# A change to a kernel

A Trainium2 kernel in raw Bass. Each change is traced through the code before it is run; then its result is given, and at the end why.

## The inputs

From the reference program:

~~~python
kernel_name = 'mk_gnn_ffn_d1_gnn_r8_cb85c2'
~~~

The reference program's inputs, by name, type and shape:

~~~text
x: float32 [384, 1024]
src: int32 [6144]
dst: int32 [6144]
edge_type_5: int32 [6144]
L0_gnn_edge_type_weights: float32 [4]
L0_gnn_wq: float32 [1024, 1024]
L0_gnn_bq: float32 [1024]
L0_gnn_wk: float32 [1024, 1024]
L0_gnn_bk: float32 [1024]
L0_gnn_wv: float32 [1024, 1024]
L0_gnn_bv: float32 [1024]
L0_gnn_wiq: float32 [1024, 1024]
L0_gnn_biq: float32 [1024]
L0_gnn_wik: float32 [1024, 1024]
L0_gnn_bik: float32 [1024]
L0_gnn_wiv: float32 [1024, 1024]
L0_gnn_biv: float32 [1024]
L0_gnn_wo: float32 [1024, 1024]
L0_gnn_bo: float32 [1024]
L0_ffn_q_w: float32 [1024, 1024]
L0_ffn_k_w: float32 [1024, 1024]
L0_ffn_v_w: float32 [64, 1024, 128]
L0_ffn_o_w: float32 [64, 128, 1024]
L0_ffn_sel_v_w: float32 [64, 1024]
L0_ffn_sel_o_w: float32 [64, 1024]
L0_ffn_route_scale: float32 [1]
~~~

## The kernel

This version passes the check below. Parts that the changes do not touch are left out, as marked.

~~~python
import concourse.bass as bass
from concourse import mybir
from contextlib import ExitStack
P = 128
N = 384
NT = N // P
D = 1024
KT = D // P
HALF = D // 2
EDGES = 6144
CHUNKS = EDGES // P
GD = 64
# ... lines 13 to 20 left out
RING = 3
U_PAIR = 3 * PAIRS
U_WO = U_PAIR + 3 * PAIRS
U_ROUTER = U_WO + 8
U_HEAD = U_ROUTER + 1
# ... lines 26 to 52 left out
R = {name: U_HEAD + n for n, name in enumerate(ring_order())}
assert U_ROUTER % RING == 2
LN_BANKS = (6, 7, 3, 4, 5, 0)
WO_BANKS = ((3, 4, 5), (0, 1, 2))
LN_STEPS = 2 * NT
RF = 2
# ... lines 59 to 66 left out
def q_bank(h):
    return 3 if h == 1 else 1
# ... lines 69 to 80 left out
def borrowed(h, n):
    return (R["q", h + 2] if h + 2 < FH else R["d", 0]) + n
class Tally:
    def __init__(self, sem):
        self.sem, self.n, self.turns = sem, 0, 0
# ... lines 86 to 88 left out
    def value(self):
        return self.turns + self.n
    def enter(self, turn, per_turn):
        self.start, self.per_turn = self.n, per_turn
        self.turns = turn * per_turn
    def leave(self, turns):
        assert self.n - self.start == self.per_turn, (self.n - self.start, self.per_turn)
        self.n, self.turns = self.start + self.per_turn * turns, 0
def gnn_switch_kernel(nc, x_in, units, biases, bo, edge_type_weights, route_scale, edge_cols, src_row, dst_row, out):
# ... lines 98 to 101 left out
    with ctx:
        def sb(name, shape, dt):
            return ctx.enter_context(nc.sbuf_tensor(name, shape, dt))
        def sem(name):
            return ctx.enter_context(nc.semaphore(name))
        w_raw = sb("w_raw", [P, RING, D], fp32)
        w_hi = sb("w_hi", [P, RING, D], f32r)
        w_lo = sb("w_lo", [P, RING, D], f32r)
        hT_hi, hT_lo = sb("hT_hi", [P, KT, N], f32r), sb("hT_lo", [P, KT, N], f32r)
        large = sb("large", [P, 6 * KT * N], f32r)
        qT_hi, qT_lo, kT_hi, kT_lo, vT_hi, vT_lo = (
            large[:, a * KT * N:(a + 1) * KT * N].rearrange("p (k n) -> p k n", k=KT) for a in range(6))
        oT_hi, oT_lo = hT_hi, hT_lo
# ... lines 115 to 132 left out
        scratch = sb("scratch", [P, 6144], fp32)
        normed = scratch[:, 3072:6144].rearrange("p (t d) -> p t d", t=NT)
        rows = scratch[:, 0:2 * PIECE * P].bitcast(int32).rearrange("p (a n) -> p a n", a=2)
        keys = scratch[:, 1536:1536 + PIECE * P]
        same = scratch[:, 3072:3072 + PIECE * (PIECE + 1) * P // 4].bitcast(bf16)
        later = scratch[:, 2304:2304 + PIECE * P]
        picked = scratch[:, 5424:5424 + 4 * CHUNKS].rearrange("p (k c) -> p k c", k=4)
        S = scratch[:, 0:6 * N].rearrange("p (t n) -> p t n", t=6)
        v2T = scratch[:, 5760:5760 + N]
        route = scratch[:, 0:3072].rearrange("p (a g e) -> p a g e", a=8, e=FE)
        F = scratch[:, 3072:3072 + NT * N].rearrange("p (t n) -> p t n", t=NT)
        gated_rows = scratch[:, 4224:4992].rearrange("p (k t d) -> p k t d", k=2, t=NT)
        gated = scratch[:, 4224:4992].rearrange("p (b n) -> p b n", b=2)
        context = scratch[:, 4992:4992 + N]
        v_sum = scratch[:, 5376:5376 + N].rearrange("p (t d) -> p t d", t=NT)
        y_rows = [scratch[:, a * D:(a + 1) * D] for a in range(4)]
        slots = scratch[:, 0:SLOTS * P].rearrange("p (a d) -> p a d", a=SLOTS)
        best = scratch[:, 5760:6048].rearrange("p (a g) -> p a g", a=6)
        tile_of = scratch[:, 6048:6096]
        place_of = scratch[:, 6096:6144]
# ... lines 153 to 155 left out
        bias = sb("bias", [P, 6, KT], fp32)
        edge = sb("edge", [P, 3, CHUNKS], int32)
        key = sb("key", [P, CHUNKS], fp32)
        dup = scratch[:, 4416:4416 + CHUNKS]
# ... lines 160 to 163 left out
        weight = scratch[:, 4480:4480 + CHUNKS]
# ... lines 165 to 193 left out
        bank = [ctx.enter_context(nc.psum_tensor(f"bank{i}", [P, 512], fp32)) for i in range(8)]
# ... lines 195 to 199 left out
        hi_ready, unit_used = sem("hi_ready"), sem("unit_used")
        lo_ready = [sem(f"lo_ready{s}") for s in range(RING)]
        x0_landed = sem("x0_landed")
        x_landed = [sem(f"x_landed{t}") for t in range(NT)]
        consts_landed, bo_landed = sem("consts_landed"), sem("bo_landed")
        pool_consts, pool_step, dve_consts = sem("pool_consts"), sem("pool_step"), sem("dve_consts")
        var_ready, rstd_ready, normed_ready = sem("var_ready"), sem("rstd_ready"), sem("normed_ready")
        normed_T, hT_hi_done, hT_lo_done = sem("normed_T"), sem("hT_hi_done"), sem("hT_lo_done")
        tile_done, act_warm, last_normed = sem("tile_done"), sem("act_warm"), sem("last_normed")
        qkv_hi_done, qkv_lo_done = sem("qkv_hi_done"), sem("qkv_lo_done")
        rows_landed, keys_made = sem("rows_landed"), sem("keys_made")
        diagonal_ready, no_edge_landed = sem("diagonal_ready"), sem("no_edge_landed")
        weights_ready, cells_ready = sem("weights_ready"), sem("cells_ready")
        edge_landed, edges_landed, mask_landed = sem("edge_landed"), sem("edges_landed"), sem("mask_landed")
        etw_abs_ready, etw_exp, etw_exp1, etw_log = (sem("etw_abs_ready"), sem("etw_exp"), sem("etw_exp1"),
                                                     sem("etw_log"))
        v2_cleared, dve_step = sem("v2_cleared"), sem("dve_step")
        q2_hi_done, q2_lo_done, k2_hi_done, k2_lo_done = (sem("q2_hi_done"), sem("q2_lo_done"), sem("k2_hi_done"),
                                                          sem("k2_lo_done"))
        v2T_ready, v2_back, v2_hi_done, v2_lo_done = (sem("v2T_ready"), sem("v2_back"), sem("v2_hi_done"),
                                                      sem("v2_lo_done"))
        scores_done, max_ready, exp_done, norm_done = (sem("scores_done"), sem("max_ready"), sem("exp_done"),
                                                       sem("norm_done"))
        probs_T, pT_hi_done, pT_lo_done = sem("probs_T"), sem("pT_hi_done"), sem("pT_lo_done")
        pair_out = sem("pair_out")
        oT_hi_done, oT_lo_done, bo_added = sem("oT_hi_done"), sem("oT_lo_done"), sem("bo_added")
        router_exp, gates_ready = sem("router_exp"), sem("gates_ready")
        ffn_consts, zeros_ready, zeros_landed = sem("ffn_consts"), sem("zeros_ready"), sem("zeros_landed")
        chosen_ready, ranks_done, ranks_copied = sem("chosen_ready"), sem("ranks_done"), sem("ranks_copied")
        slots_known = sem("slots_known")
        context_T, gated_rows_ready = sem("context_T"), sem("gated_rows_ready")
        gated_rows_landed, slots_landed = sem("gated_rows_landed"), sem("slots_landed")
        hots_ready, rows_found, rows_known = sem("hots_ready"), sem("rows_found"), sem("rows_known")
        slots_T, gcT_hi_done, gcT_lo_done = sem("slots_T"), sem("gcT_hi_done"), sem("gcT_lo_done")
        y_done, y_act, y_dve = sem("y_done"), sem("y_act"), sem("y_dve")
        y_landed = [sem(f"y_landed{b}") for b in range(STAGES)]
        gated_T, sums_landed, sums_added = sem("gated_T"), [sem(f"sums_landed{t}") for t in range(NT)], sem("sums_added")
        fq_hi_done, fq_lo_done, fk_hi_done, fk_lo_done = (sem("fq_hi_done"), sem("fq_lo_done"), sem("fk_hi_done"),
                                                          sem("fk_lo_done"))
# ... lines 239 to 244 stand in the diff
        o_landed, o_hi_ready, o_lo_ready = [sem(f"o_landed{t}") for t in range(NT)], sem("o_hi_ready"), sem("o_lo_ready")
        x_stored, out_stored = sem("x_stored"), sem("out_stored")
        def out_part(table, n):
            return table[:, n // 2 * 2:n // 2 * 2 + 2, n % 2 * HALF:(n % 2 + 1) * HALF]
        def stage(h, i):
            b = i % STAGES
            if b < 4:
                return y_rows[(b + 3) % 4]
            if b < 6:
                return w_raw[:, borrowed(h, b - 4) % RING, :]
            return x[:, b - 6, :]
        def turned(chunk):
            return bank[5][:, P:2 * P] if chunk == 3 else bank[(7, 6, 7)[chunk]][:]
        def gc_at(table, e):
            return table[e] if e < 2 else table[2][:, e - 2, :]
# ... lines 260 to 265 stand in the diff
        @block.sync
        def _(sp):
            def load_x(t):
                sp.dma_start(x[:, t, :], x_tiles[:, t, :]).then_inc(x_landed[t], 16)
            def load_first(s):
                sp.dma_start(w_raw[:, s, :], units[s]).then_inc(raw_landed[s], 16)
            for f in range(2):
                cols = slice(f * HALF, (f + 1) * HALF)
                sp.dma_start(x[:, 0, cols], x_tiles[:, 0, cols]).then_inc((x0_landed, x_landed[0])[f], 16)
            load_x(1)
            load_x(2)
            load_first(0)
            load_first(1)
            sp.dma_start(rows[:, 0, :], src_row[0].partition_broadcast(P)).then_inc(rows_landed, 16)
            sp.dma_start(rows[:, 1, :], dst_row[0].partition_broadcast(P)).then_inc(rows_landed, 16)
            load_first(2)
            sp.dma_start(bo_row, bo.partition_broadcast(P)).then_inc(bo_landed, 16)
            sp.wait_ge(pool_consts, 3)
            for t, others in enumerate((slice(1, 3), slice(0, 3, 2), slice(0, 2))):
                sp.dma_start(mask_blocks[:, t, others, :],
                             no_edge.unsqueeze(1).to_broadcast([P, 2, P])).then_inc(no_edge_landed, 16)
            with sp.Fori(1, U_PAIR // RING) as turn:
                for s in range(RING):
                    sp.wait_ge(lo_ready[s], turn)
                    sp.dma_start(w_raw[:, s, :], units[turn * RING + s]).then_inc(raw_landed[s], 16)
            with sp.Fori(U_PAIR // RING, U_PAIR // RING + 4) as turn:
                for s in range(RING):
                    sp.wait_ge(lo_ready[s], turn)
                    sp.dma_start(w_raw[:, s, :], units[turn * RING + s]).then_inc(raw_landed[s], 16)
            sp.wait_ge(zeros_ready, 1)
            sp.dma_start(sums_dram[N:2 * N, :].rearrange("(p r) d -> p (r d)", p=P).rearrange("p (c d) -> p c d", d=P),
                         zeros[:].unsqueeze(1).to_broadcast([P, 3 * KT, P])).then_inc(zeros_landed, 16)
            sp.dma_start(slots_dram.rearrange("(a p) d -> p a d", p=P),
                         zeros[:].unsqueeze(1).to_broadcast([P, SLOTS, P])).then_inc(zeros_landed, 16)
            with sp.Fori(U_PAIR // RING + 4, U_HEAD // RING) as turn:
                for s in range(RING):
                    sp.wait_ge(lo_ready[s], turn)
                    sp.dma_start(w_raw[:, s, :], units[turn * RING + s]).then_inc(raw_landed[s], 16)
            def load_unit(*name):
                r = R[name]
                sp.wait_ge(lo_ready[r % RING], r // RING)
# ... lines 307 to 329 left out
            for i in range(8):
                load_unit("v", 0, i)
                if i == 2:
                    sp.wait_ge(out_added, 2 * NT)
# ... lines 334 to 358 left out
            for f in range(2):
                for t in range(NT):
                    sp.wait_ge(out_added, 2 * NT + NT * f + t + 1)
# ... lines 362 to 365 left out
        def _(pool):
# ... lines 367 to 371 left out
            def rstds_of(turn):
                for t in range(NT):
                    n = turn * NT + t + 1
# ... lines 375 to 377 left out
                    pool.wait_ge(pool_step, 3 + turn + n)
                    pool.tensor_tensor(shift[:, t:t + 1], neg_mean[:, t:t + 1], rstd[:, t:t + 1],
                                       ALU.mult).then_inc(rstd_ready, 1)
            def make_lo(u, s):
                pool.wait_ge(hi_ready, u + 1)
                pool.tensor_tensor(w_lo[:, s, :], w_raw[:, s, :], w_hi[:, s, :].bitcast(fp32),
                                   ALU.subtract).then_inc(lo_ready[s], 1)
# ... lines 385 to 425 left out
            with pool.Fori(U_PAIR // RING + 2, U_HEAD // RING) as turn:
                for s in range(RING):
                    make_lo(turn * RING + s, s)
            rstds_of(1)
            def lo_of(*name):
                r = R[name]
                s = r % RING
                pool.wait_ge(hi_ready, r + 1)
                pool.tensor_tensor(w_lo[:, s, :], w_raw[:, s, :], w_hi[:, s, :].bitcast(fp32),
                                   ALU.subtract).then_inc(lo_ready[s], 1)
# ... lines 436 to 496 left out
        def _(act):
# ... lines 498 to 500 left out
            for dst, src in ((etw[:], edge_type_weights.partition_broadcast(P)), (bias[:], biases),
                             (rs[:], route_scale.partition_broadcast(P))):
                act.dma_start(dst, src).then_inc(consts_landed, 16)
            def hi_at(base, step, per):
                first, turn = base
# ... lines 506 to 508 left out
                act.wait_ge(raw_landed[s], turn * (16 * per // RING) + landed)
                act.wait_ge(unit_used, turn * per + (u - (RING - 1)))
                act.activation(w_hi[:, s, :], w_raw[:, s, :], ACT.Copy).then_inc(hi_ready, 1)
            def hi_fixed(u, fresh=False):
                s = u % RING
                act.wait_ge(raw_landed[s], 16 * (u // RING + 1))
                if not fresh:
                    act.wait_ge(unit_used, u - (RING - 1))
                act.activation(w_hi[:, s, :], w_raw[:, s, :], ACT.Copy).then_inc(hi_ready, 1)
            def normalise(turn, t):
                act.wait_ge(rstd_ready, turn * NT + t + 1)
                act.activation(normed[:, t, :], x[:, t, :], ACT.Identity, scale=rstd[:, t:t + 1],
                               bias=shift[:, t:t + 1]).then_inc(normed_ready, 1)
            def hT_his(turn, t):
                for f in range(2):
                    n = 2 * t + f
                    act.wait_ge(normed_T, turn * LN_STEPS + n + 1)
                    act.activation(hT_hi[:, 4 * f:4 * f + 4, t * P:(t + 1) * P],
                                   bank[LN_BANKS[n]][:].rearrange("p (k n) -> p k n", k=4),
                                   ACT.Copy).then_inc(hT_hi_done, 1)
# ... lines 529 to 534 left out
            hT_his(0, 0)
            hT_his(0, 1)
            hT_his(0, 2)
# ... lines 538 to 546 left out
            with act.Fori(0, PAIRS) as j:
                for i, dst in enumerate((qT_hi, kT_hi, vT_hi)):
                    act.wait_ge(unit_used, j * 3 + i + 1)
                    act.activation(dst[:, j, :], bank[i][:, 0:N], ACT.Identity,
# ... lines 551 to 555 left out
            def q2_hi_of(turn, b):
                act.wait_ge(unit_used, U_PAIR + 1 + turn * 3)
                act.activation(q2_hi[:], bank[6][:, 0:N], ACT.Identity, bias=b).then_inc(q2_hi_done, 1)
            def k2_hi_of(turn, b, at=6):
                act.wait_ge(unit_used, U_PAIR + 2 + turn * 3)
                act.activation(k2_hi[:], bank[at][:, 0:N], ACT.Identity, bias=b).then_inc(k2_hi_done, 1)
            def v2_hi_of(pair):
                act.wait_ge(v2_back, pair + 1)
                act.activation(v2_hi.rearrange("p t (a d) -> p t a d", a=2)[:, :, :, 0:GD],
                               bank[7][:, 0:N].rearrange("p (t a d) -> p t a d", t=NT, a=2),
                               ACT.Copy).then_inc(v2_hi_done, 1)
            def pT_hi_of(pair, head, group=None):
                banks = NT * (head if group is None else group)
                for m in range(NT):
                    act.wait_ge(probs_T, pair * 6 + NT * head + m + 1)
                    act.activation(pT_hi[:, head, m, :], bank[banks + m][:, 0:N], ACT.Copy).then_inc(pT_hi_done, 1)
# ... lines 572 to 575 left out
                    act.activation(S[:, c, :], S[:, c, :], ACT.Exp, bias=neg_mx[:, c:c + 1],
                                   accum_out=row_sum[:, c:c + 1]).then_inc(exp_done, 1)
            def oT_hi_of(pair, at):
                act.wait_ge(pair_out, pair + 1)
                act.activation(oT_hi[:, at, :], bank[7][:, 0:N], ACT.Copy).then_inc(oT_hi_done, 1)
            q2_hi_of(0, bias[:, 3, 0:1])
            hi_fixed(U_PAIR + 3)
            k2_hi_of(0, bias[:, 4, 0:1], 0)
            hi_fixed(U_PAIR + 4)
            act.wait_ge(bo_added, PAIRS)
            act.wait_ge(edges_landed, 16 * CHUNKS)
            act.dma_start(mask8[:], mask_dram.rearrange("(t p n) k -> p t (n k)", t=NT, p=P)).then_inc(mask_landed, 16)
            exp_of(0, 0)
            exp_of(0, 1)
            with act.Fori(1, PAIRS) as j:
                hi_at((U_PAIR, j), 2, 3)
                q2_hi_of(j, bias[:, 3, bass.ds(j, 1)])
                v2_hi_of(j - 1)
                pT_hi_of(j - 1, 0)
                hi_at((U_PAIR, j), 3, 3)
                pT_hi_of(j - 1, 1)
                k2_hi_of(j, bias[:, 4, bass.ds(j, 1)])
                hi_at((U_PAIR, j), 4, 3)
                oT_hi_of(j - 1, j - 1)
                exp_of(j, 0)
                exp_of(j, 1)
            hi_fixed(U_WO + 2)
            pT_hi_of(PAIRS - 1, 0)
            v2_hi_of(PAIRS - 1)
            hi_fixed(U_WO + 3)
            pT_hi_of(PAIRS - 1, 1, 0)
            hi_fixed(U_WO + 4)
            oT_hi_of(PAIRS - 1, PAIRS - 1)
            for u in range(U_WO + 5, U_ROUTER + 1):
                hi_fixed(u)
            normalise(1, 0)
            normalise(1, 1)
# ... lines 613 to 622 stand in the diff
                act.wait_ge(unit_used, need)
                act.activation(dst[:], bank[b][:, 0:N], ACT.Copy).then_inc(done, 1)
            def f_exp_of(head):
                if head > 1:
                    act.wait_ge(y_landed[0], landed(head - 1, 0))
                for t in range(NT):
                    act.wait_ge(f_max, head * NT + t + 1)
                    act.activation(F[:, t, :], bank[SF[t]][:, 0:N], ACT.Exp, bias=neg_mx[:, t:t + 1],
                                   scale=FFN_SCALE, accum_out=row_sum[:, t:t + 1]).then_inc(f_exp, 1)
            def fv_hi_of(head):
                act.wait_ge(v_gated, head * 6 + 6)
                act.activation(v2_hi[:, :, 0:P], v_sum, ACT.Copy).then_inc(fv_hi_done, 1)
            def f_pT_hi_of(head, banks=TF):
                for m in range(NT):
                    act.wait_ge(f_probs_T, head * NT + m + 1)
                    act.activation(pT_hi[:, 0, m, :], bank[banks[m]][:, 0:N], ACT.Copy).then_inc(f_pT_hi, 1)
            def context_of(head):
                act.wait_ge(f_context, head + 1)
                act.activation(context, bank[context_bank(head)][:, 0:N], ACT.Copy).then_inc(context_ready, 1)
            def hi_ring(*name):
                r = R[name]
                s = r % RING
                act.wait_ge(raw_landed[s], 16 * (r // RING + 1))
                act.wait_ge(unit_used, r - (RING - 1))
                act.activation(w_hi[:, s, :], w_raw[:, s, :], ACT.Copy).then_inc(hi_ready, 1)
            def hi_out(h, n):
                act.wait_ge(o_landed[n % NT], 16 * (h * len(range(n % NT, 8, NT)) + n // NT + 1))
                if h:
                    act.wait_ge(y_done, SLOTS * h)
                act.activation(out_part(o_hi, n), x[:, n % NT, :].rearrange("p (k n) -> p k n", k=2),
                               ACT.Copy).then_inc(o_hi_ready, 1)
            def q_hi(h):
                f_hi_of(q2_hi, q_bank(h), fq_hi_done, R["q", h] + 1)
            def k_hi(h):
                f_hi_of(k2_hi, k_bank(h), fk_hi_done, R["k", h] + 1)
            def gcT_hi_of(h, chunk):
                order = (0, 1, 3, 2).index(chunk)
                act.wait_ge(slots_T, 4 * h + order + 1)
                act.activation(gcT_hi[chunk], turned(chunk), ACT.Copy).then_inc(gcT_hi_done, 1)
            def y_out(h, i, f):
                n = h * SLOTS + i
                act.wait_ge(y_done, n + 1)
                if f == 0:
                    if n >= STAGES:
                        act.wait_ge(y_landed[i % STAGES], landed(h, i % STAGES) + 16 * (i // STAGES))
                    if 4 <= i < 6:
                        r = borrowed(h, i - 4)
                        act.wait_ge(lo_ready[r % RING], r // RING + 1)
                act.activation(stage(h, i)[:, f * HALF:(f + 1) * HALF], bank[YF[i % 2][f]][:],
                               ACT.Copy).then_inc(y_act, 1)
            def gc_hi_of(e):
# ... lines 674 to 676 left out
                act.activation(gc_at(gc_his, e), bank[1 + e % 2][:, 0:N], ACT.Copy).then_inc(gc_hi_done, 1)
# ... lines 678 to 728 left out
            def load_sums(n):
# ... lines 730 to 732 left out
                dst = x[:, n, :] if n < NT else y_rows[n - NT]
                act.dma_start(dst, sums_dram[n * P:(n + 1) * P, :]).then_inc(sums_landed[n % NT], 16)
# ... lines 735 to 745 left out
        def _(dve):
# ... lines 747 to 757 left out
            def hT_los(turn, t):
                for f in range(2):
                    n = 2 * t + f
                    dve.wait_ge(hT_hi_done, turn * LN_STEPS + n + 1)
                    to = (slice(None), slice(4 * f, 4 * f + 4), slice(t * P, (t + 1) * P))
                    dve.tensor_tensor(hT_lo[to], bank[LN_BANKS[n]][:].rearrange("p (k n) -> p k n", k=4),
                                      hT_hi[to].bitcast(fp32), ALU.subtract).then_inc(hT_lo_done, 1)
# ... lines 765 to 789 left out
            def make_lo(turn, s):
                dve.wait_ge(hi_ready, turn * RING + (s + 1))
                dve.tensor_tensor(w_lo[:, s, :], w_raw[:, s, :], w_hi[:, s, :].bitcast(fp32),
                                  ALU.subtract).then_inc(lo_ready[s], 1)
# ... lines 794 to 796 left out
            def qkv_lo_of(j, i, dst, hi):
                dve.wait_ge(qkv_hi_done, j * 3 + i + 1)
                dve.scalar_tensor_tensor(dst[:, j, :], bank[i][:, 0:N], bias[:, i, bass.ds(j, 1)],
# ... lines 800 to 860 left out
            def split_lo(dst, src, hi, b, done):
                if b is None:
                    dve.tensor_tensor(dst, src, hi.bitcast(fp32), ALU.subtract).then_inc(done, 1)
                else:
                    dve.scalar_tensor_tensor(dst, src, b, hi.bitcast(fp32), ALU.add, ALU.subtract).then_inc(done, 1)
# ... lines 866 to 887 left out
            def norm_of(pair, head):
                cs = slice(NT * head, NT * head + NT)
# ... lines 890 to 895 left out
            def v2T_of(pair, b):
                dve.wait_ge(unit_used, pair * 3 + (U_PAIR + 3))
# ... lines 898 to 933 left out
            def add_gnn(f, t):
                dve.tensor_tensor(x[:, t, f * HALF:(f + 1) * HALF], bank[WO_BANKS[f][t]][:, 0:HALF],
                                  x[:, t, f * HALF:(f + 1) * HALF], ALU.add).then_inc(out_added, 1)
            dve.wait_ge(unit_used, U_WO + 4)
            for t in range(NT):
                add_gnn(0, t)
            dve.wait_ge(out_added, NT)
            for t in range(NT):
                layer_stats(t, 0)
            for t in range(NT):
                if t < NT - 1:
                    dve.wait_ge(tile_done, t + 1)
                else:
                    dve.wait_ge(unit_used, U_WO + 8)
                add_gnn(1, t)
                dve.wait_ge(out_added, NT + t + 1)
# ... lines 950 to 1066 left out
            def f_lo_of(dst, hi, b, hi_done, lo_done, head):
                dve.wait_ge(hi_done, head + 1)
                split_lo(dst[:], bank[b][:, 0:N], hi[:], None, lo_done)
            def gate_copy(head):
                step.add(dve.tensor_copy(v_gate[:], gates[:, :, bass.ds(head * FE, FE)]))
            def gate_values(head, g, need):
                dve.wait_ge(unit_used, need)
# ... lines 1074 to 1110 left out
            def lo_of(*name):
                r = R[name]
                s = r % RING
                dve.wait_ge(hi_ready, r + 1)
                dve.tensor_tensor(w_lo[:, s, :], w_raw[:, s, :], w_hi[:, s, :].bitcast(fp32),
                                  ALU.subtract).then_inc(lo_ready[s], 1)
# ... lines 1117 to 1120 left out
            def q_lo(h):
                f_lo_of(q2_lo, q2_hi, q_bank(h), fq_hi_done, fq_lo_done, h)
# ... lines 1123 to 1150 left out
            def y_out(h, i):
# ... lines 1152 to 1155 left out
                if 4 <= i < 6:
                    r = borrowed(h, i - 4)
                    dve.wait_ge(lo_ready[r % RING], r // RING + 1)
# ... lines 1159 to 1168 left out
            def add_out_tile(f, t, banks):
                dve.tensor_tensor(x[:, t, f * HALF:(f + 1) * HALF], bank[banks[t]][:, 0:HALF],
                                  x[:, t, f * HALF:(f + 1) * HALF], ALU.add).then_inc(out_added, 1)
            def add_out(f, need, banks):
                dve.wait_ge(unit_used, need)
# ... lines 1174 to 1179 left out
            gate_values(0, 0, R["v", 0, 3] + 1)
# ... lines 1181 to 1183 left out
            gate_values(0, 1, R["v", 0, 7] + 1)
            f_pT_lo_of(0)
            fv_lo_of(0)
            for h in range(1, FH):
# ... lines 1188 to 1205 left out
                gate_values(h, 0, R["v", h, 3] + 1)
# ... lines 1207 to 1214 left out
                gate_values(h, 1, R["v", h, 7] + 1)
# ... lines 1216 to 1231 left out
                c = (GROUPS - 1) * FE + e
                dve.tensor_tensor(gated[:, e % 2, :].rearrange("p (t d) -> p t d", t=NT),
                                  bank[turned_bank(FH - 1)][:, 0:N].rearrange("p (t d) -> p t d", t=NT),
                                  gates[:, :, c:c + 1].to_broadcast([P, NT, P]), ALU.mult).then_inc(gated_ready, 1)
            def gc_lo_of(e):
                dve.wait_ge(gc_hi_done, e + 1)
                split_lo(gc_at(gc_los, e), bank[1 + e % 2][:, 0:N], gc_at(gc_his, e), None, gc_lo_done)
            def add_sums(t):
                dve.wait_ge(sums_landed[t], 32)
                dve.tensor_tensor(x[:, t, :], x[:, t, :], y_rows[t], ALU.add).then_inc(sums_added, 1)
            gate_context(0)
            gate_context(1)
            for e in range(3):
                y_out(FH - 2, SLOTS - 3 + e)
                gc_lo_of(e)
                gate_context(e + 2)
            for e in range(3, FE):
                gc_lo_of(e)
                if e + 2 < FE:
                    gate_context(e + 2)
            for t in range(NT):
                add_sums(t)
            dve.wait_ge(sums_added, NT)
            add_out(0, R["d", 3] + 1, OF_LAST[0])
            for t in range(NT):
                if t < NT - 1:
                    dve.wait_ge(tile_done, NT - 1 + t + 1)
                else:
                    dve.wait_ge(unit_used, R["d", 7] + 1)
                add_out_tile(1, t, OF_LAST[1])
        @block.tensor
        def _(pe):
            def three(dst, a_hi, a_lo, b_hi, b_lo, first, last):
                pe.matmul(dst, a_hi, b_hi, start=first, stop=False)
                pe.matmul(dst, a_hi, b_lo, start=False, stop=False)
                return pe.matmul(dst, a_lo, b_hi, start=False, stop=last)
# ... lines 1268 to 1276 stand in the diff
                last.then_inc(unit_used, 1)
            def row_unit(turns, u, banks, a_hi, a_lo, i, third=None, second_half=None):
                s = unit_ready(turns, u)
                for kk in range(2):
                    c = slice(kk * HALF, (kk + 1) * HALF)
                    if kk and second_half:
                        pe.wait_ge(*second_half)
                    for t in range(NT):
                        tok = slice(t * P, (t + 1) * P)
                        k = 2 * i + kk
                        if third and t == 2 and k == 0:
                            pe.wait_ge(*third)
                        last = three(bank[banks[t]][:, 0:HALF], a_hi[:, k, tok], a_lo[:, k, tok], w_hi[:, s, c],
                                     w_lo[:, s, c], k == 0, k == KT - 1)
                last.then_inc(unit_used, 1)
            def closing_row_unit(u, banks, a_hi, a_lo):
                s = unit_ready(0, u)
                for t in range(NT):
                    tok = slice(t * P, (t + 1) * P)
                    for kk in range(2):
                        c = slice(kk * HALF, (kk + 1) * HALF)
                        k = 6 + kk
                        last = three(bank[banks[t]][:, 0:HALF], a_hi[:, k, tok], a_lo[:, k, tok], w_hi[:, s, c],
                                     w_lo[:, s, c], False, k == KT - 1)
                    last.then_inc(unit_used if t == NT - 1 else tile_done, 1)
            def turn(dst, src):
                return pe.transpose(dst, src, ident[:])
            def normed_turns(turns, t):
                if turns == 0 and t == NT - 1:
                    pe.wait_ge(last_normed, 1)
                else:
                    pe.wait_ge(normed_ready, turns * (NT - 1) + t + 1)
                for f in range(2):
                    n = 2 * t + f
                    for kk in range(4):
                        k = 4 * f + kk
                        last = turn(bank[LN_BANKS[n]][:, kk * P:(kk + 1) * P], normed[:, t, k * P:(k + 1) * P])
                    last.then_inc(normed_T, 1)
            pe.wait_ge(pool_consts, 2)
            for t in range(NT):
                normed_turns(0, t)
            pe.wait_ge(hT_lo_done, LN_STEPS)
            for i in range(3):
                column_unit(0, i, bank[i], hT_hi, hT_lo)
            with pe.Fori(1, PAIRS) as j:
                for i in range(3):
                    pe.wait_ge(qkv_lo_done, j * 3 + (i - 2))
                    column_unit(j, i, bank[i], hT_hi, hT_lo)
            def scores_of(pair):
                pe.wait_ge(q2_lo_done, pair + 1)
                pe.wait_ge(k2_lo_done, pair + 1)
                for t in range(NT):
                    tok = slice(t * P, (t + 1) * P)
                    for n, (a, b) in enumerate(((q2_hi, k2_hi), (q2_hi, k2_lo), (q2_lo, k2_hi))):
                        for head in range(2):
                            p = slice(GD * head, GD * head + GD)
                            last = pe.matmul(bank[NT * head + t][:, 0:N], a[p, tok], b[p, :], start=n == 0,
# ... lines 1334 to 1336 left out
            def probs_of(pair, head, group=None):
                banks = NT * (head if group is None else group)
                pe.wait_ge(norm_done, pair * 6 + NT * head + NT)
                for m in range(NT):
                    for t in range(NT):
                        last = turn(bank[banks + m][:, t * P:(t + 1) * P],
                                    S[:, NT * head + t, m * P:(m + 1) * P])
                    last.then_inc(probs_T, 1)
            def values_back(pair):
                pe.wait_ge(v2T_ready, pair + 1)
                for t in range(NT):
                    last = turn(bank[7][:, t * P:(t + 1) * P], v2T[:, t * P:(t + 1) * P])
                last.then_inc(v2_back, 1)
            def attend(pair):
                pe.wait_ge(v2_lo_done, pair + 1)
                pe.wait_ge(pT_lo_done, pair * 6 + 6)
                for head in range(2):
                    c = slice(GD * head, GD * head + P)
                    for m in range(NT):
                        last = three(bank[7][:, 0:N], v2_hi[:, m, c], v2_lo[:, m, c], pT_hi[:, head, m, :],
# ... lines 1357 to 1359 left out
            column_unit(0, U_PAIR, bank[6], qT_hi, qT_lo)
            pe.wait_ge(qkv_lo_done, PAIRS * 3 - 1)
            column_unit(0, U_PAIR + 1, bank[0], kT_hi, kT_lo)
            pe.wait_ge(qkv_lo_done, PAIRS * 3)
            column_unit(0, U_PAIR + 2, bank[7], vT_hi, vT_lo)
            scores_of(0)
            pe.wait_ge(v2_cleared, 2)
            with pe.Fori(1, PAIRS) as j:
                pe.wait_ge(k2_lo_done, j)
                column_unit(j, U_PAIR, bank[6], qT_hi, qT_lo)
                values_back(j - 1)
                probs_of(j - 1, 0)
                probs_of(j - 1, 1)
                pe.wait_ge(q2_lo_done, j + 1)
                column_unit(j, U_PAIR + 1, bank[6], kT_hi, kT_lo)
                attend(j - 1)
                scores_of(j)
                pe.wait_ge(oT_lo_done, j)
                column_unit(j, U_PAIR + 2, bank[7], vT_hi, vT_lo)
            def project(n, second_half=None):
                row_unit(0, U_WO + n, WO_BANKS[n // 4], oT_hi, oT_lo, n % 4,
                         second_half=second_half)
            pe.wait_ge(max_ready, PAIRS * 2)
            project(0)
            probs_of(PAIRS - 1, 0)
            values_back(PAIRS - 1)
            project(1)
            pe.wait_ge(pT_lo_done, PAIRS * 6 - NT)
            probs_of(PAIRS - 1, 1, 0)
            project(2)
            attend(PAIRS - 1)
            project(3, (oT_lo_done, PAIRS))
            project(4)
            project(5)
            s_6, s_7 = unit_ready(0, U_WO + 6), unit_ready(0, U_WO + 7)
            for t in range(NT):
                tok = slice(t * P, (t + 1) * P)
                for k in range(4, KT):
                    s = s_7 if k > 5 else s_6
                    c = slice(k % 2 * HALF, (k % 2 + 1) * HALF)
                    last = three(bank[WO_BANKS[1][t]][:, 0:HALF], oT_hi[:, k, tok], oT_lo[:, k, tok], w_hi[:, s, c],
                                 w_lo[:, s, c], False, k == KT - 1)
# ... lines 1402 to 1424 stand in the diff
                row_unit(0, R["v", h, i], VF[g], hT_hi, hT_lo, i % 4, third)
            def f_scores_of(head):
                pe.wait_ge(fq_lo_done, head + 1)
                pe.wait_ge(fk_lo_done, head + 1)
                for t in range(NT):
                    tok = slice(t * P, (t + 1) * P)
                    three(bank[SF[t]][:, 0:N], q2_hi[:, tok], q2_lo[:, tok], k2_hi[:], k2_lo[:], True,
                          True).then_inc(f_scores, 1)
            def f_probs_of(head, banks=TF):
                pe.wait_ge(f_norm, head * NT + NT)
                for m in range(NT):
                    for t in range(NT):
                        last = turn(bank[banks[m]][:, t * P:(t + 1) * P], F[:, t, m * P:(m + 1) * P])
                    last.then_inc(f_probs_T, 1)
            def f_attend(head):
                pe.wait_ge(fv_lo_done, head + 1)
                for m in range(NT):
                    pe.wait_ge(f_pT_lo, head * NT + m + 1)
                    last = three(bank[context_bank(head)][:, 0:N], v2_hi[:, m, 0:P],
                                 v2_lo[:, m, 0:P], pT_hi[:, 0, m, :], pT_lo[:, 0, m, :], m == 0, m == NT - 1)
                last.then_inc(f_context, 1)
            def context_turns(h):
                pe.wait_ge(context_ready, h + 1)
                for t in range(NT):
                    last = turn(bank[turned_bank(h)][:, t * P:(t + 1) * P], context[:, t * P:(t + 1) * P])
                last.then_inc(context_T, 1)
            def rank_outputs():
                pe.wait_ge(chosen_ready, 1)
                pe.wait_ge(ffn_consts, 10)
                pe.wait_ge(f_exp, NT)
                groups = FH * FE
                for t in range(NT):
                    for before in range(t + 1):
                        pe.matmul(bank[7][:, t * groups:(t + 1) * groups], ahead if before == t else ones,
                                  chosen[:, before, :], start=before == 0, stop=before == t)
                for t in range(NT):
# ... lines 1461 to 1463 left out
            def slot_turns(h, chunk):
                dst = turned(chunk)
                if chunk == 2:
                    pe.wait_ge(gcT_lo_done, 4 * h + 1)
                for j in range(4 if chunk < 3 else 1):
                    last = turn(dst[:, j * P:(j + 1) * P], slots[:, 4 * chunk + j, :])
# ... lines 1470 to 1474 left out
                    last = pe.matmul(bank[5][:, 0:2 * SLOTS], hot_row[:, c, :], hot_tile[:, c, :], start=c == 0,
                                     stop=c == 5)
                last.then_inc(rows_found, 1)
            def output_tile(h, i):
                n = h * SLOTS + i
                if i == 0:
                    pe.wait_ge(v_gated, 6 * (h + 1) + 3)
                    pe.wait_ge(gcT_lo_done, 4 * h + 3)
                if i == 1:
                    pe.wait_ge(rows_known, h + 1)
                if i == 8:
                    pe.wait_ge(gcT_lo_done, 4 * h + 4)
                if n >= 2:
                    pe.wait_ge(y_act, act_rows(n - 1))
                    pe.wait_ge(y_dve, dve_rows(n - 1))
                c = slice(i % 4 * P, (i % 4 + 1) * P)
                a_hi, a_lo = gcT_hi[i // 4][:, c], gcT_lo[i // 4][:, c]
                if i < FE:
                    if i % 2 == 0:
                        pe.wait_ge(o_lo_ready, 8 * h + i + 2)
                    e = i
                else:
                    c = h * OVER + i - FE
                    e = pe.value_load(over_expert[0:1, c:c + 1], min_val=0, max_val=FE - 1)
                for f in range(2):
                    if i < FE:
                        b_hi, b_lo = o_hi[:, e, f * HALF:(f + 1) * HALF], o_lo[:, e, f * HALF:(f + 1) * HALF]
                    else:
                        b_hi, b_lo = (a[:, bass.ds(e, 1), f * HALF:(f + 1) * HALF].rearrange("p e n -> p (e n)")
                                      for a in (o_hi, o_lo))
                    last = three(bank[YF[i % 2][f]][:], a_hi, a_lo, b_hi, b_lo, True, True)
                last.then_inc(y_done, 1)
            def gated_turns(e):
                pe.wait_ge(gated_ready, e + 1)
                if e >= 2:
                    pe.wait_ge(gc_lo_done, e - 1)
                for t in range(NT):
                    last = turn(bank[1 + e % 2][:, t * P:(t + 1) * P], gated[:, e % 2, t * P:(t + 1) * P])
                last.then_inc(gated_T, 1)
            column_unit(0, R["q", 0], bank[q_bank(0)], hT_hi, hT_lo)
            column_unit(0, R["k", 0], bank[k_bank(0)], hT_hi, hT_lo)
            pe.wait_ge(router_exp, 1)
            for i in range(4):
                value_unit(0, i)
            f_scores_of(0)
            value_unit(0, 4)
            value_unit(0, 5)
            rank_outputs()
            value_unit(0, 6)
            value_unit(0, 7)
            pe.wait_ge(ranks_copied, 1)
            f_probs_of(0)
            pe.wait_ge(v_gated, NT)
            column_unit(0, R["q", 1], bank[q_bank(1)], hT_hi, hT_lo)
            pe.wait_ge(f_pT_lo, NT)
            column_unit(0, R["k", 1], bank[k_bank(1)], hT_hi, hT_lo)
            f_attend(0)
            for h in range(1, FH):
                pe.wait_ge(context_ready, h)
                if h == 1:
                    pe.wait_ge(fq_lo_done, 2)
                else:
                    pe.wait_ge(y_act, act_rows(SLOTS * (h - 1)))
                    pe.wait_ge(y_dve, dve_rows(SLOTS * (h - 1)))
                value_unit(h, 0)
                if h == 1:
                    context_turns(0)
                f_scores_of(h)
                for i in range(1, 4):
                    value_unit(h, i)
                f_probs_of(h)
                pe.wait_ge(gated_rows_ready, 6 * h)
                value_unit(h, 4)
                value_unit(h, 5)
                if h == 1:
                    value_unit(h, 6)
                pe.wait_ge(f_pT_lo, NT * (h + 1))
                pe.wait_ge(slots_landed, 16 * h)
                for chunk in (0, 1, 3):
# ... lines 1554 to 1569 left out
                if h < FH - 1:
                    column_unit(0, R["q", h + 1], bank[q_bank(h + 1)], hT_hi, hT_lo)
                    column_unit(0, R["k", h + 1], bank[k_bank(h + 1)], hT_hi, hT_lo)
            def dense_unit(n):
                u = R["d", n]
                f, i = n // 4, n % 4
                s = unit_ready(0, u)
                for kk in range(2):
                    k = 2 * i + kk
                    c = slice(kk * HALF, (kk + 1) * HALF)
                    pe.wait_ge(gc_lo_done, k + 1)
                    for t in range(NT):
                        tok = slice(t * P, (t + 1) * P)
                        last = three(bank[OF_LAST[f][t]][:, 0:HALF], gc_at(gc_his, k)[:, tok], gc_at(gc_los, k)[:, tok],
                                     w_hi[:, s, c], w_lo[:, s, c], k == 0, k == KT - 1)
                last.then_inc(unit_used, 1)
# ... lines 1586 to 1596 left out
            s = unit_ready(0, R["d", 7])
            for t in range(NT):
                tok = slice(t * P, (t + 1) * P)
                for kk in range(2):
                    c = slice(kk * HALF, (kk + 1) * HALF)
                    last = three(bank[OF_LAST[1][t]][:, 0:HALF], gc_at(gc_his, 6 + kk)[:, tok], gc_at(gc_los, 6 + kk)[:, tok],
                                 w_hi[:, s, c], w_lo[:, s, c], False, kk == 1)
                last.then_inc(unit_used if t == NT - 1 else tile_done, 1)
def kernel(**inputs):
# ... lines 1606 to 1611 left out
    def column_units(w):
        o = w.shape[0] // P
        return w.reshape(o, P, KT, P).transpose(0, 3, 2, 1).reshape(o, P, D)
# ... lines 1615 to 1634 left out
    arrays = {
        "x": a["x"],
        "units": np.concatenate(lots),
        "biases": np.stack([g[n].reshape(KT, P).T for n in ("bq", "bk", "bv", "biq", "bik", "biv")], axis=1),
# ... lines 1639 to 1641 left out
        "edge_cols": np.stack([a[n].reshape(CHUNKS, P).T for n in ("src", "dst", "edge_type_5")], axis=1),
        "src_row": np.concatenate([a["src"], a["src"][:PIECE * P]]).reshape(PAIRS + 1, PIECE * P),
        "dst_row": np.concatenate([a["dst"], a["dst"][:PIECE * P]]).reshape(PAIRS + 1, PIECE * P),
# ... lines 1645 to 1654 left out
~~~

## The check

Each version is built for the chip and then run in the instruction-level simulator with its race detector on. The run must end, and the outputs must be finite and agree with the reference within bounds. A version can fail by a data race, a semaphore race, a deadlock, NaN or inf, wrong values, a read of memory that it has not written, or a refusal by the build. The simulator fills memory that was never written with NaN and refuses most reads of bytes that still belong to an earlier tile.

## Change 1, to the kernel above

~~~diff
--- before.py
+++ after.py
@@ -239,6 +239,7 @@
         v_gated, fv_hi_done, fv_lo_done = sem("v_gated"), sem("fv_hi_done"), sem("fv_lo_done")
         f_scores, f_max, f_exp, f_norm = sem("f_scores"), sem("f_max"), sem("f_exp"), sem("f_norm")
         f_probs_T, f_pT_hi, f_pT_lo = sem("f_probs_T"), sem("f_pT_hi"), sem("f_pT_lo")
+        logits_ready, logits_back = sem("logits_ready"), sem("logits_back")
         f_context, context_ready = sem("f_context"), sem("context_ready")
         gated_ready, gc_hi_done, gc_lo_done, out_added = (sem("gated_ready"), sem("gc_hi_done"), sem("gc_lo_done"),
                                                           sem("out_added"))
@@ -260,6 +261,7 @@
         gc_his = q2_hi[:], k2_hi[:], large[:, 0:6 * N].rearrange("p (e n) -> p e n", e=6)
         gc_los = q2_lo[:], k2_lo[:], large[:, 2560:2560 + 6 * N].rearrange("p (e n) -> p e n", e=6)
         bo_row = mask8[:].rearrange("p t n -> p (t n)")[:, 0:D]
+        logits_T = scratch[:, 3072:3072 + N]
         x_tiles = x_in.rearrange("(t p) d -> p t d", p=P)
         out_tiles = out.rearrange("(t p) d -> p t d", p=P)
         block = ctx.enter_context(nc.Block())
@@ -613,10 +615,12 @@
             hT_his(1, 0)
             normalise(1, 2)
             hT_his(1, 1)
+            hT_his(1, 2)
             hi_fixed(U_ROUTER + 1)
-            hT_his(1, 2)
             hi_fixed(U_ROUTER + 2)
             act.wait_ge(unit_used, U_ROUTER + 1)
+            act.activation(logits_T, bank[RF][:, 0:N], ACT.Copy).then_inc(logits_ready, 1)
+            act.wait_ge(logits_back, 1)
             act.activation(route[:, 0].rearrange("p g e -> p (g e)"), bank[RF][:, 0:N], ACT.Exp,
                            scale=-1.0).then_inc(router_exp, 1)
             def f_hi_of(dst, b, done, need):
@@ -1268,9 +1272,11 @@
             def unit_ready(turns, u):
                 pe.wait_ge(lo_ready[u % RING], turns + (u // RING + 1))
                 return u % RING
-            def column_unit(turns, u, dst, b_hi, b_lo):
+            def column_unit(turns, u, dst, b_hi, b_lo, between=None):
                 s = unit_ready(turns, u)
                 for k in range(KT):
+                    if between and k == 2:
+                        between()
                     c = slice(k * P, (k + 1) * P)
                     last = three(dst[:, 0:N], w_hi[:, s, c], w_lo[:, s, c], b_hi[:, k, :], b_lo[:, k, :], k == 0,
                                  k == KT - 1)
@@ -1402,23 +1408,18 @@
                     if t == NT - 1 and k == 5:
                         last.then_inc(unit_used, 1)
                 last.then_inc(unit_used if t == NT - 1 else tile_done, 1)
-            def router(t):
-                pe.wait_ge(hT_lo_done, LN_STEPS + 2 * t + 2)
-                tok = slice(t * P, (t + 1) * P)
-                for k in range(KT):
-                    c = slice(k * P, (k + 1) * P)
-                    s = U_ROUTER % RING
-                    last = three(bank[RF][:, tok], hT_hi[:, k, tok], hT_lo[:, k, tok], w_hi[:, s, c], w_lo[:, s, c],
-                                 k == 0, k == KT - 1)
-                return last
-            normed_turns(1, 0)
-            normed_turns(1, 1)
-            pe.wait_ge(lo_ready[U_ROUTER % RING], U_ROUTER // RING + 1)
-            pe.wait_ge(out_added, 2 * NT)
-            router(0)
-            normed_turns(1, 2)
-            router(1)
-            router(2).then_inc(unit_used, 1)
+            def router():
+                pe.wait_ge(hT_lo_done, 2 * LN_STEPS)
+                pe.wait_ge(out_added, 2 * NT)
+                column_unit(0, U_ROUTER, bank[RF], hT_hi, hT_lo)
+            def logit_turns():
+                pe.wait_ge(logits_ready, 1)
+                for t in range(NT):
+                    last = turn(bank[RF][:, t * P:(t + 1) * P], logits_T[:, t * P:(t + 1) * P])
+                last.then_inc(logits_back, 1)
+            for t in range(NT):
+                normed_turns(1, t)
+            router()
             def value_unit(h, i):
                 g = i // 4
                 third = (v_gated, h * 6 + 1) if g else None
~~~

### Trace

1. The hunks in order.
- Semaphores: adds `logits_ready` and `logits_back`.
- Views: adds `logits_T = scratch[:, 3072:3072 + N]`, fp32, 384 columns.
- ACT: `hT_his(1, 2)` moves ahead of `hi_fixed(U_ROUTER + 1)`. After the wait on `unit_used`, a Copy of bank 2 (`RF = 2`) into `logits_T` increments `logits_ready`. Then comes `act.wait_ge(logits_back, 1)`, then the old Exp.
- PE: `column_unit` gains `between=None`, which is called at k == 2 if given.
- PE: `router(t)` becomes `router()`, a `column_unit` of `U_ROUTER` into bank 2. A function `logit_turns()` is defined: it waits on `logits_ready`, does three transposes into bank 2 and increments `logits_back`. All three `normed_turns(1, t)` now come before the router.

2. Orientation. The old `three(bank[RF][:, tok], hT_hi[:, k, tok], ..., w_hi[:, s, c], ...)` had tokens stationary, so partitions were tokens. The new call has `w_hi[:, s, c]` stationary and `b_hi[:, k, :]` moving with 384 columns, so partitions are the 128 router columns and the free axis is tokens. The output is 384 fp32 = 1536 bytes, within one 2 KiB bank. The weight block is still contraction rows by 128 outputs in both forms, so the product is the transpose of the old one. A transpose per 128 tokens would restore the layout that Exp expects. The arithmetic closes, provided that the transposes run.

3. Bank 2 before the router. `WO_BANKS[1] = (0, 1, 2)`, so bank 2 holds the last Wo half-tile until `add_gnn(1, 2)` reads it. `router()` still waits `out_added >= 2 * NT` = 6. Its group starts with `start` at k == 0. This closes on that wait.

4. Does moving `normed_turns(1, 2)` ahead of the `out_added` wait race on banks 5 and 0? `LN_BANKS[4]` = 5 and `LN_BANKS[5]` = 0. Bank 5 was read by `add_gnn(0, 2)`, and DVE waits `out_added >= NT` before statistics. Bank 0 is read by `add_gnn(1, 0)`, after which DVE waits `out_added >= 4` before going on. `normed_turns(1, 2)` waits `normed_ready >= 1 * 2 + 2 + 1 = 5`, the increment of `normalise(1, 2)`, which needs `rstd_ready >= 6`. The statistics lines feeding that are left out, but tile 2's normalisation takes the finished row of x, and DVE's printed waits on `out_added` for tiles 0 and 1 precede `add_gnn(1, 2)`. No race shows in the printed lines.

5. Does the new ACT order stall? ACT runs `normalise(1, 0)`, `normalise(1, 1)`, `hT_his(1, 0)`, `normalise(1, 2)`, `hT_his(1, 1)`, `hT_his(1, 2)`. The last needs `normed_T >= 6 + 4 + 1 = 11` and then 12. PE delivers these after `normed_ready` 5, with no other wait between. Then `hi_fixed(U_ROUTER + 1)` needs `unit_used >= U_ROUTER - 1` and `hi_fixed(U_ROUTER + 2)` needs `unit_used >= U_ROUTER`. The eight Wo units, `U_WO` to `U_WO + 7`, bring `unit_used` to `U_WO + 8` = `U_ROUTER`. Both close without the router.

6. The router's own waits. `hT_lo_done >= 2 * LN_STEPS` = 12 needs the DVE residuals for all six steps, which need `hT_hi_done` up to 12 from step 5. The order of DVE's residuals among other work is in left-out lines. Any DVE wait on `hi_ready` for the next head unit can still be met, since step 5 shows ACT reaching those conversions without the router. `unit_ready` waits `lo_ready[2] >= U_ROUTER // 3 + 1`; Pool's `Fori` up to `U_HEAD // RING` makes that residual before `rstds_of(1)`. `column_unit` ends with `unit_used` raised to `U_ROUTER + 1`, the value ACT awaits.

7. The bytes of `logits_T`. Scratch columns 3072 to 3455 are the start of `normed` tile 0. PE read them in `normed_turns(1, 0)`, whose increments of `normed_T` ACT awaited in `hT_his(1, 0)`. Moreover ACT waited for `unit_used >= U_ROUTER + 1`, which is later on PE. `route` covers 0 to 3071 and does not overlap. `F` shares the start, but ACT writes it after its wait on `logits_back`. ScalarE may read PSUM and write SBUF, and bank 2 is complete at the wait. The copy is legal and ordered.

8. Who raises `logits_back`? The wait is `act.wait_ge(logits_back, 1)`. The semaphore is created in this diff, so no left-out older line can name it. Its single increment is `last.then_inc(logits_back, 1)` inside `def logit_turns():`. Defining that Python function issues nothing; a call must trace it. The diff's calls after the definitions are `normed_turns(1, t)` in the loop and `router()`. `router()` calls `column_unit(0, U_ROUTER, bank[RF], hT_hi, hT_lo)`, with `between` left at None.

9. Could the call come through `between`? The `if between and k == 2` hook is fit for the unit after the router, so that PE works while ACT copies. The unchanged call there is `column_unit(0, R["q", 0], bank[q_bank(0)], hT_hi, hT_lo)`, followed by `column_unit(0, R["k", 0], bank[k_bank(0)], hT_hi, hT_lo)`. Neither passes `between`, and neither is in a hunk. Omitted lines are unaltered by the diff and belong to a version in which `logit_turns` did not exist. The function is never called, so `logits_back` stays 0.

10. Following the stop. ACT finishes the copy, raises `logits_ready` to 1 and blocks at `logits_back >= 1`. Its Exp never runs, so `router_exp` stays 0. PE goes on to the q unit of head 0 if its residual is made, then at the latest blocks at `pe.wait_ge(router_exp, 1)`. No other engine increments `logits_back`. Every schedule ends here, and the run cannot finish. SP's later loads and output stores depend on `lo_ready` and `out_added`, which stop advancing.

11. Does anything fail before the stop? The new operands are fp32 copies and f32r matmuls of the same form as other column units. Bank 2 is read by ACT only after `unit_used`, and PE's next work goes to `q_bank(0)` = 1, a different bank. Growth is two semaphores and no SBUF. A semaphore race is not possible on a semaphore with no increment. Nothing printed fails earlier.

12. Weighing. The reordered turns and the reuse of `normed` hold. The missing call is certain on every schedule: ACT waits for `logits_back`, which nothing raises, and PE then waits for `router_exp`, which only ACT's blocked Exp raises. The forecast is a deadlock around the router.

Verdict before the run: it deadlocks (chance of passing: 3 in 100).

### Result

The version deadlocked.

~~~text
DeadlockException: Deadlock detected!
simulate(): machine quiescent with 30 timeline(s) still parked — deadlock:
  core 0 I-175: parked on SemWait { wait: SyncWait { sync_type: semaphore, id: 107, ant_name: Some("lo_ready2"), wait_mode: sem_ge_imm, wait_value: Some(20), wait_reg: None }, receive_overhead_ns: 0 }
  core 0 I-1859: parked on SemWait { wait: SyncWait { sync_type: semaphore, id: 213, ant_name: Some("logits_back"), wait_mode: sem_ge_imm, wait_value: Some(1), wait_reg: None }, receive_overhead_ns: 8 }
  core 0 I-3392: parked on SemWait { wait: SyncWait { sync_type: semaphore, id: 162, ant_name: Some("router_exp"), wait_mode: sem_ge_imm, wait_value: Some(1), wait_reg: None }, receive_overhead_ns: 7 }
[cut]
~~~

## Trying a fix

Steps 8 to 10 found this fault. ACT is parked on `logits_back` at 1, because nothing calls `logit_turns()`, and PE on `router_exp` at 1, behind the blocked Exp. The first printed wait, `lo_ready2` at 20, is likely SP's ring load stalled downstream; the list is cut.

~~~diff
--- before.py
+++ after.py
@@ -1513,5 +1513,5 @@
                     last = turn(bank[1 + e % 2][:, t * P:(t + 1) * P], gated[:, e % 2, t * P:(t + 1) * P])
                 last.then_inc(gated_T, 1)
-            column_unit(0, R["q", 0], bank[q_bank(0)], hT_hi, hT_lo)
+            column_unit(0, R["q", 0], bank[q_bank(0)], hT_hi, hT_lo, logit_turns)
             column_unit(0, R["k", 0], bank[k_bank(0)], hT_hi, hT_lo)
             pe.wait_ge(router_exp, 1)
~~~

The hook issues the three transposes after two k steps of the q unit. They wait for ACT's copy, so bank 2 is free, and the open sum lies in bank 1. ACT needs nothing from the q unit before that copy, so no cycle forms. The parked `router_exp` wait shows that PE passes this unit's weight wait. Risks are a left-out user of the `logits_T` bytes or a later fault so far hidden; both look small. Chance of passing: 91 in 100.

The patched version passed the check.

The run confirms that one argument on the q unit ends the deadlock and that the outputs pass; the patched version was not run on a chip. The patch cures the fault and gives up nothing of the change: the q unit's first two k steps can still overlap ACT's copy. A plain call of `logit_turns()` right after `router()` would also issue the increment, without that overlap. That the `lo_ready2` wait is SP's remains a likely reading. The printed wait on `router_exp` names no engine either, and the list is cut, so it does not by itself show that PE passes the q unit's weight wait. The pass shows it: `unit_ready` comes before the hook, so PE met that wait before `logits_back` was raised.

## Why change 1 failed

The rule comes from the code: a wait for a count above its semaphore's value ends only if an issued instruction raises the semaphore, and a `def` issues nothing until it is called. Before the change the Exp waited only for `unit_used`, which the called `router(2).then_inc(unit_used, 1)` raised, so no helper stood between the router and the Exp.

A chip would hang too (not run): by the code no instruction raises the semaphore, and the Trainium skill's page on debugging hangs lists unsatisfiable semaphore waits as a cause.

The trace in hindsight. The forecast of a deadlock was right. Step 8 decided it, step 9 ruled out the `between` hook, and step 10 named the two parks on ACT and PE. These three steps hold.

Steps 4 and 6 rested partly on left-out DVE lines. ACT's park at `logits_back`, which lies behind its wait for the router's `unit_used`, showed that the moved turns and the router itself did not stall, and the patched version's pass showed no race there. Step 10 left open whether the q unit's residual is made; the patched run shows that it is, before `logits_back` is raised. The trace named no second fault, and the patched version showed none.

To carry over. When a change adds a wait whose only increment sits in a new helper or callback, find the call or argument that issues that helper, and check that it comes on its engine before any wait that depends on the blocked one.
